# A change to a kernel

A Trainium2 kernel in Tile. Each change is traced through the code before it is run; then its result is given, and at the end why.

## The inputs

From the reference program:

~~~python
kernel_name = 'mk_gps_d2_gnn_r8_40cd40'
~~~

The reference program's inputs, by name, type and shape:

~~~text
x: float32 [1250, 512]
src: int32 [40000]
dst: int32 [40000]
edge_attr_8: float32 [40000, 8]
L0_gnn_Wq: float32 [512, 512]
L0_gnn_bq: float32 [512]
L0_gnn_Wk: float32 [512, 512]
L0_gnn_bk: float32 [512]
L0_gnn_Wv: float32 [512, 512]
L0_gnn_bv: float32 [512]
L0_gnn_Wo: float32 [512, 512]
L0_gnn_bo: float32 [512]
L0_gnn_ln_att_g: float32 [512]
L0_gnn_ln_att_b: float32 [512]
L0_gnn_ln_ff_g: float32 [512]
L0_gnn_ln_ff_b: float32 [512]
L0_gnn_W1: float32 [1024, 512]
L0_gnn_b1: float32 [1024]
L0_gnn_W2: float32 [512, 1024]
L0_gnn_b2: float32 [512]
L0_mix_Wq: float32 [512, 8, 64]
L0_mix_bq: float32 [8, 64]
L0_mix_Wk: float32 [512, 8, 64]
L0_mix_bk: float32 [8, 64]
L0_mix_Wv: float32 [512, 8, 64]
L0_mix_bv: float32 [8, 64]
L0_mix_Wo: float32 [8, 64, 512]
L0_mix_bo: float32 [512]
L0_mix_ln1_scale: float32 [512]
L0_mix_ln1_bias: float32 [512]
L0_mix_W1: float32 [512, 256]
L0_mix_b1: float32 [256]
L0_mix_W2: float32 [256, 512]
L0_mix_b2: float32 [512]
L0_mix_ln2_scale: float32 [512]
L0_mix_ln2_bias: float32 [512]
L0_ffn_ln_g: float32 [512]
L0_ffn_ln_b: float32 [512]
L0_ffn_Wq: float32 [512, 512]
L0_ffn_Wk: float32 [512, 512]
L0_ffn_Wv: float32 [512, 512]
L0_ffn_Wo: float32 [512, 512]
L0_ffn_qn_g: float32 [64]
L0_ffn_kn_g: float32 [64]
L0_ffn_gate_W: float32 [512, 8]
L0_ffn_gate_b: float32 [8]
L0_ffn_W1: float32 [8, 512, 256]
L0_ffn_b1: float32 [8, 256]
L0_ffn_W2: float32 [8, 256, 512]
L0_ffn_b2: float32 [8, 512]
L1_gnn_W_gcn: float32 [512, 512]
L1_gnn_b_gcn: float32 [512]
L1_gnn_W_dense: float32 [512, 512]
L1_gnn_b_dense: float32 [512]
L1_mix_w_qkv: float32 [1536, 512]
L1_mix_w_proj: float32 [512, 512]
L1_mix_b_proj: float32 [512]
L1_mix_w_q: float32 [8, 64]
L1_mix_w_k: float32 [8, 64]
L1_ffn_w_q: float32 [512, 512]
L1_ffn_keys: float32 [8, 256, 2, 32]
L1_ffn_weight_down_embed: float32 [8192, 512]
L1_ffn_weight_up_embed: float32 [8192, 512]
~~~

## The kernel

This version passes the check below. Parts that the changes do not touch are left out, as marked.

~~~python
import math
from contextlib import ExitStack
import numpy as np
import concourse.bass as bass
import concourse.tile as tile
from concourse import mybir
from concourse.masks import make_identity
from concourse._compat import with_exitstack
F32 = mybir.dt.float32
BF16 = mybir.dt.bfloat16
I32 = mybir.dt.int32
U32 = mybir.dt.uint32
AF = mybir.ActivationFunctionType
OP = mybir.AluOpType
# ... lines 15 to 18 left out
P = 128
N = 1250
NP = 1280
NT = NP // P
TAIL = N - (NT - 1) * P
C = 512
KC = C // P
# ... lines 26 to 41 left out
CHUNKS = ((0, 512), (512, 512), (1024, 256))
GROUPS = ((0, 4), (4, 4), (8, 2))
NEXP = 8
# ... lines 45 to 59 left out
def tile_gps_layers(ctx: ExitStack, tc: tile.TileContext, a, out):
    nc = tc.nc
    const = ctx.enter_context(tc.tile_pool(name="const", bufs=1))
# ... lines 63 to 69 left out
    def ps_tr(shape=(P, 512), name="tr"):
        return psum.tile(list(shape), F32, tag="tr", bufs=2, name=name)
    ident = const.tile([P, P], F32, name="ident")
# ... lines 73 to 78 left out
    spread = const.tile([H, KC, P], F32, name="spread")
# ... lines 80 to 96 left out
    def col(name, j=0, n=1, p0=0, p1=P):
        c0 = COLS[name][0] + j
        return cols[p0:p1, c0:c0 + n]
# ... lines 100 to 133 left out
    def transposed(dst, tiles, t, gain=None, shift=None):
        ps = ps_tr((P, KC, P))
        for c in range(KC):
            nc.tensor.transpose(ps[:, c, :], tiles[:, c * P:(c + 1) * P], ident)
        to = dst[:, :, t * P:(t + 1) * P]
# ... lines 139 to 147 left out
    def node_mm(ps, xT, t, w, n0=0, n1=C):
# ... lines 149 to 196 left out
    nc.vector.scalar_tensor_tensor(key, key, float(NP), dstf, op0=OP.mult, op1=OP.add)
# ... lines 198 to 205 left out
    for c0 in range(0, EC, P):
        cn = min(P, EC - c0)
        ps = ps_tr((P, P))
# ... lines 209 to 214 left out
    ps = ps_tr((P, P))
# ... lines 216 to 218 left out
    ps = ps_tr((P, P))
# ... lines 220 to 238 left out
    def scatter_edges():
# ... lines 240 to 266 left out
        def scatter(acc, cnt, c0, g, place):
            tot = pew.tile([P, B, CH], F32, name="tot", bufs=NB)
            nc.vector.tensor_reduce(tot[:, :g], acc[:, :g].rearrange("p c (t n) -> p c n t", t=3),
                                    axis=AX.X, op=OP.add)
# ... lines 271 to 276 left out
            for c in range(g):
# ... lines 278 to 284 left out
                cur.append(st)
            scattered.append(cur)
        even = None
        for c0 in range(0, EC, G):
# ... lines 289 to 302 left out
            if og:
# ... lines 304 to 313 left out
                nc.vector.tensor_reduce(cnt[:, :og], cnts[:, :3 if ng else 2, :og].rearrange("p k c -> p c k"),
                                        axis=AX.X, op=OP.add)
# ... lines 316 to 321 left out
    with tc.tile_pool(name="mix", bufs=1) as pm, tc.tile_pool(name="mixw", bufs=2) as pw:
# ... lines 323 to 331 left out
        xnT = pm.tile([P, KC, NP], F32, tag="a", name="xnT")
# ... lines 333 to 346 left out
        nc.vector.tensor_scalar_add(bqe, col("mix_bq", 0, 4), eps)
# ... lines 348 to 374 left out
        qpT = pm.tile([P, KC, NP], F32, tag="c", name="qpT")
        for c0, cn in CHUNKS:
# ... lines 377 to 387 left out
        hT = pm.tile([P, KC, NP], F32, tag="a", name="hT")
# ... lines 389 to 410 left out
        hid = pm.tile([P, 2, NP], F32, tag="c", name="hid")
        for c0, cn in CHUNKS:
            for m in range(2):
                ps = ps_mm()
                chan_mm(ps[:, :cn], w1, m, hT, c0, cn)
                nc.scalar.activation(hid[:, m, c0:c0 + cn], ps[:, :cn], AF.Relu, bias=col("mix_b1", m))
# ... lines 417 to 432 left out
    kT = pg.tile([P, KC, NP], F32, name="kT")
    va = pg.tile([P, NT, C], F32, name="gva")
    with tc.tile_pool(name="gqkv", bufs=2) as pq:
# ... lines 436 to 439 left out
        zT = pq.tile([P, KC, NP], F32, name="zT", bufs=1)
        for t in range(NT):
            z = pq.tile([P, C], F32, tag="z", name="z")
            norm(pq, z, xn[:, t, :], 1e-5, "lnz")
            transposed(zT, z, t, "att_g", "att_b")
# ... lines 445 to 447 left out
        for c0, cn in CHUNKS:
            for m in range(KC):
                ps = ps_mm()
                chan_mm(ps[:, :cn], wk, m, zT, c0, cn)
                nc.vector.tensor_scalar(kT[:, m, c0:c0 + cn], ps[:, :cn], col("gnn_bk", m), None, op0=OP.add)
                ps = ps_mm()
                chan_mm(ps[:, :cn], wq, m, zT, c0, cn)
                qs = pq.tile([P, 512], F32, tag="qs", name="qs", bufs=3)
                nc.scalar.activation(qs[:, :cn], ps[:, :cn], AF.Identity, bias=col("gnn_bq", m))
                nc.sync.dma_start(q_d[:, m, c0:c0 + cn], qs[:, :cn])
                pump(1)
        for t in range(NT):
            ps = ps_mm()
            node_mm(ps, zT, t, wv)
# ... lines 462 to 467 left out
        for m in range(KC):
# ... lines 469 to 471 left out
            nc.scalar.copy(qs, ps)
            nc.sync.dma_start(wgd_d[:, m, :], qs)
            pump(1)
        ps = ps_mm()
        mm(ps, [(col("gcn_b", c).to_broadcast([P, P]), wd[:, c, :]) for c in range(KC)])
# ... lines 477 to 481 left out
        nc.vector.tensor_tensor(bd, own_head, col("l1_wq", 0, 4)[:, :, None].to_broadcast([P, KC, H]), op=OP.mult)
        ps = ps_tr((P, KC, H))
        for m in range(KC):
            mm(ps[:, m, :], [(wqn[:, c, m * P:(m + 1) * P], bd[:, c, :]) for c in range(KC)])
        nc.scalar.copy(fold_q[:, :, :H], ps)
# ... lines 487 to 490 left out
    adj_v = adj[0:NKEY, :].rearrange("(s d) c -> s (d c)", d=NP)
    with (tc.tile_pool(name="gatt", bufs=1) as pa, tc.tile_pool(name="gattw", bufs=2) as pw,
          tc.tile_pool(name="gpsum", bufs=1, space=PSUM) as psum):
        tiles, scores, weights = {}, {}, {}
        def ps_one():
            return psum.tile([P, KC, P], F32, tag="one", bufs=2, name="one")
        def load_tile(t):
            sl = pw.tile([P, NP, CH], F32, tag="slab", name="slab")
# ... lines 499 to 503 left out
            tiles[t] = [sl, q]
        def count(t):
            cnt = pa.tile([P, NP], F32, name="cnt")
            nc.scalar.copy(cnt, tiles[t][0][:, :, H])
            nc.sync.dma_start(cnt_d[t * P:(t + 1) * P, :], cnt)
            nc.gpsimd.dma_start(deg_d, cnt, **({"accum_op": OP.add} if t else {}))
            none = pw.tile([P, NP], BF16, tag="none", name="none")
            tiles[t] += [none, pw.tile([P, H], F32, tag="den", name="den")]
            return cnt
        def mark(t, cnt):
            nc.vector.tensor_scalar(tiles[t][2], cnt, 0.0, -BIG, op0=OP.is_equal, op1=OP.mult)
        def score(t, m):
            q = tiles[t][1]
# ... lines 517 to 522 left out
        def maxima(t, m):
            none, sc, exs = tiles[t][2], scores.pop((t, m)), []
            low = pw.tile([P, 2], F32, tag="low", name="low")
            for e in range(2):
                ex = pw.tile([P, NP], F32, tag="ex", name="ex", bufs=6)
                nc.vector.tensor_tensor_reduce(
                    out=ex, in0=sc[e][:, :NP], in1=none, scale=-0.125, scalar=-LOWEST,
                    op0=OP.add, op1=OP.min, accum_out=low[:, e:e + 1])
                exs.append(ex)
# ... lines 532 to 537 left out
        def weigh(t, m):
            sl, den = tiles[t][0], tiles[t][3]
            exs = scores.pop((t, m))[0]
# ... lines 541 to 545 left out
        def turn(t, m, e):
            wT = pw.tile([P, NT, P], F32, tag="wT", name="wT", bufs=3)
            for d0, dn in GROUPS:
                ps = ps_one()
                for k in range(dn):
                    nc.tensor.transpose(ps[:, k, :], weights[t, m][e][:, (d0 + k) * P:(d0 + k + 1) * P], ident)
                nc.scalar.copy(wT[:, d0:d0 + dn, :], ps[:, :dn])
            weights[t, m][e] = wT
        def values(t, m):
            turned = weights.pop((t, m))
            av = ps_one()
            for d in range(NT):
                for e in range(2):
                    hd = 2 * m + e
                    nc.tensor.matmul(av[half(e), 0, :], lhsT=va[:, d, hd * D:(hd + 1) * D], rhs=turned[e][:, d, :],
                                     start=d == 0, stop=d == NT - 1)
            return av
        def keep(t, m, av):
            if m == 0:
                tiles[t].append(pw.tile([P, KC, P], F32, tag="attT", name="attT"))
            nc.scalar.copy(tiles[t][4][:, m, :], av[:, 0, :])
        def divisors(t):
            den = tiles[t][3]
            nc.vector.scalar_tensor_tensor(den, den, 0.0, den, op0=OP.is_equal, op1=OP.add)
            nc.vector.reciprocal(den, den)
            ps = ps_one()
            nc.tensor.transpose(ps[:H, 0, :], den, ident)
# ... lines 573 to 585 stand in the diff
        n = len(steps)
        def stage(i, back):
            return steps[i - back] if 0 <= i - back < n else None
        load_tile(0)
# ... lines 590 to 602 stand in the diff
                if nxt:
                    score(*nxt)
                if now:
                    exponentials(*now)
                    if now[1] == KC - 1 and now[0] + 1 < NT:
                        cnt = count(now[0] + 1)
                if turned:
                    keep(*turned, av)
                if last:
                    weigh(*last)
                    turn(*last, 0)
                if now and now[1] == KC - 1 and now[0] + 1 < NT:
                    mark(now[0] + 1, cnt)
# ... lines 616 to 622 stand in the diff
        return psum.tile(list(shape), F32, tag="acc", bufs=2, name=name)
    X = ctx.enter_context(tc.tile_pool(name="X", bufs=1)).tile([P, NT, C], F32, name="X")
    s_y = ctx.enter_context(ExitStack())
    yT = s_y.enter_context(tc.tile_pool(name="fy", bufs=1)).tile([P, KC, NP], F32, name="yT")
    s_fw = s_y.enter_context(ExitStack())
    pfw = s_fw.enter_context(tc.tile_pool(name="fw", bufs=1, side="right"))
    hmv = pfw.tile([P, NT, 2], F32, name="hmv")
    hr = pfw.tile([P, NT], F32, name="hr")
    def two_norms(pool, t0, t1):
        n = t1 - t0
        for t in range(t0, t1):
            st = pool.tile([P, 6], F32, tag="ln_st", name="lnast")
            nc.vector.bn_stats(st, X[:, t, :])
            nc.vector.bn_aggr(hmv[:, t, :], st)
        v = hmv[:, t0:t1, 1]
# ... lines 638 to 642 left out
        nc.vector.tensor_mul(hr[:, t0:t1], r1, r2)
    def node_norm(pool, t, x_t, eps, name):
# ... lines 645 to 651 left out
        nc.scalar.activation(s, w, AF.Sqrt)
        r = pool.tile([P, 2], F32, tag="nn_r", name=name + "r")
        nc.vector.reciprocal(r[:, 0:1], s)
        nc.vector.tensor_scalar(s, r[:, 0:1], r[:, 0:1], w, op0=OP.mult, op1=OP.mult)
        nc.vector.tensor_scalar(s, s, -0.5, 1.5, op0=OP.mult, op1=OP.add)
        nc.vector.tensor_scalar(r[:, 0:1], r[:, 0:1], s, None, op0=OP.mult)
# ... lines 658 to 663 stand in the diff
            attT = pw.tile([P, KC, P], F32, tag="attT", name="attT", bufs=5)
            nc.sync.dma_start(attT, att_d[:, :, t * P:(t + 1) * P])
            xb = pw.tile([P, C], F32, tag="xb", name="xb", bufs=5)
            nc.sync.dma_start(xb, xb_d[t * P:(t + 1) * P, :])
            inputs[t] = attT, xb
        def fetch_xm(t):
            inputs[t] = pw.tile([P, C], F32, tag="xm", name="xm")
            nc.sync.dma_start(inputs[t], xm_d[t * P:(t + 1) * P, :])
        def first_layer(c, m):
            c0, cn = CHUNKS[c]
            if m == 0:
                hTs[c] = pw.tile([P, 8, 512], F32, tag="hT", name="hT")
            ps = ps_mm()
            chan_mm(ps[:, :cn], w1, m, zT, c0, cn)
            nc.scalar.activation(hTs[c][:, m, :cn], ps[:, :cn], AF.Silu, bias=col("gnn_b1", m))
# ... lines 679 to 685 stand in the diff
                if t < NT:
                    attT, xb = inputs.pop(t)
                    ps = ps_mm()
                    node_mm(ps, attT, 0, wo)
                    nc.vector.tensor_tensor(X[:, t, :], ps, xb, op=OP.add)
                    if t + 5 < NT:
                        fetch(t + 5)
                    r = node_norm(pw, t, X[:, t, :], 1e-5, "lnf")
                    zs[t] = pw.tile([P, C], F32, tag="z", name="z", bufs=3)
                    nc.scalar.activation(zs[t], X[:, t, :], AF.Identity, scale=r[:, 0:1], bias=r[:, 1:2])
                if t == 3:
                    w2 = load_w(pf, "gnn_W2T", 8, C, tag="w2")
                if t > 1:
                    x = t - 2
                    z = zs.pop(x)
                    ps = ps_tr((P, KC, P))
                    for c in range(KC):
                        nc.tensor.transpose(ps[:, c, :], z[:, c * P:(c + 1) * P], ident)
                    to = zT[:, :, x * P:(x + 1) * P]
                    for c in range(KC):
                        if c % 2:
                            nc.scalar.activation(to[:, c, :], ps[:, c, :], AF.Identity, scale=col("ff_g", c),
                                                 bias=col("ff_b", c))
# ... lines 709 to 719 stand in the diff
                    if c + 1 < len(CHUNKS):
                        for m in range(8 * k // n, 8 * (k + 1) // n):
                            first_layer(c + 1, m)
                    ps = ps_mm()
                    node_mm(ps, hTs[c], k, w2)
                    nc.vector.tensor_tensor(X[:, t, :], ps, X[:, t, :], op=OP.add)
# ... lines 726 to 742 stand in the diff
    with (tc.tile_pool(name="fatt", bufs=1) as pf, tc.tile_pool(name="fattw", bufs=2) as pw,
          tc.tile_pool(name="fpsum", bufs=1, space=PSUM) as psum):
        wk, wq, wv, wo = fw
        gains = pf.tile([P, 2], F32, name="gains")
        for x, name in enumerate(("kn_g", "qn_g")):
            g0 = COLS[name][0]
# ... lines 749 to 753 left out
        nc.sync.dma_start(gw[:, :, :NEXP], a["L0_ffn_gate_W"].rearrange("(c p) o -> p c o", p=P))
        gb = rows_bc(pmw, a["L0_ffn_gate_b"], 1, NEXP, name="gb")
        eb2 = pmw.tile([P, C], F32, name="eb2", bufs=1)
        for j in range(P // HG):
            nc.sync.dma_start(eb2[j * HG:j * HG + NEXP, :], a["L0_ffn_b2"])
# ... lines 759 to 763 left out
        cmask = pf.tile([P, NP], BF16, name="cmask")
        nc.vector.memset(cmask, 0.0)
        nc.vector.tensor_scalar(cmask[:, NP - P:], diff, 0.0, -BIG, op0=OP.is_gt, op1=OP.mult)
        kT = pf.tile([P, KC, NP], F32, name="fkT")
        va = pf.tile([P, NT, C], F32, name="fva")
        prep, tiles, scores, weights = {}, {}, {}, {}
# ... lines 770 to 773 left out
        def hx(t):
            z = prep[t]["z"]
            ps = ps_one("hx")
            for c in range(KC):
                nc.tensor.transpose(ps[:, c, :], z[:, c * P:(c + 1) * P], ident)
            h = prep[t]["h"] = pw.tile([P, KC, P], F32, tag="h", name="h")
            for c in range(KC):
                if c < 2:
                    nc.scalar.activation(h[:, c, :], ps[:, c, :], AF.Identity, scale=col("hx_g", c),
                                         bias=col("hx_b", c))
                else:
                    nc.vector.tensor_scalar(h[:, c, :], ps[:, c, :], col("hx_g", c), col("hx_b", c),
# ... lines 786 to 790 left out
        def heads(t, x, w):
# ... lines 792 to 795 left out
            nc.scalar.copy(prep[t]["kq"][:, x], ps)
            nc.scalar.activation(prep[t]["sq"][:, x], prep[t]["kq"][:, x], AF.Square)
        def unit_sums(t):
            ss = prep[t]["ss"] = pw.tile([P, 2 * H], F32, tag="ss", name="ss")
            nc.vector.tensor_reduce(ss, prep[t]["sq"].rearrange("p x (h d) -> p (x h) d", h=H), axis=AX.X,
# ... lines 801 to 805 left out
        def unit_scales(t):
            w, s = prep[t].pop("ss"), prep[t].pop("root")
# ... lines 808 to 815 left out
        def turn_heads(t):
            qt = pw.tile([P, KC, P], F32, tag="qt", name="qt")
            kq = prep.pop(t)["kq"]
            for x, to in ((0, kT[:, :, t * P:(t + 1) * P]), (1, qt)):
                ps = ps_one("ut")
                for m in range(KC):
                    nc.tensor.transpose(ps[:, m, :], kq[:, x, m * P:(m + 1) * P], ident)
                nc.scalar.activation(to, ps, AF.Copy, scale=gains[:, x:x + 1])
            tiles[t] = {"q": qt}
        def blocks(t):
            return [(d0, min(512, (t + 1) * P - d0)) for d0 in range(0, (t + 1) * P, 512)]
        def score(t, m):
            scores[t, m] = []
            for d0, dn in blocks(t):
                sc = [flat(ps_one("sc")) for _ in range(2)]
                for e in range(2):
                    nc.tensor.matmul(sc[e][:, :dn], lhsT=tiles[t]["q"][half(e), m, :],
                                     rhs=kT[half(e), m, d0:d0 + dn], start=True, stop=True)
                scores[t, m].append(sc)
        def maxima(t, m):
            n = (t + 1) * P
            sc, nb = scores.pop((t, m)), len(blocks(t))
            if m == 0:
                tiles[t]["den"] = pw.tile([P, H], F32, tag="den", name="den")
            low = pw.tile([P, 2, 3], F32, tag="low", name="low")
            exs = [pw.tile([P, NP], F32, tag="ex", name="ex", bufs=4) for _ in range(2)]
            for k, (d0, dn) in enumerate(blocks(t)):
                for e in range(2):
                    nc.vector.tensor_tensor_reduce(
                        out=exs[e][:, d0:d0 + dn], in0=sc[k][e][:, :dn], in1=cmask[:, NP - n + d0:NP - n + d0 + dn],
                        scale=-0.125, scalar=-LOWEST, op0=OP.add, op1=OP.min, accum_out=low[:, e, k:k + 1])
            if nb > 1:
                least = pw.tile([P, 2], F32, tag="least", name="least")
                nc.vector.tensor_reduce(least, low[:, :, :nb], axis=AX.X, op=OP.min)
# ... lines 850 to 853 left out
        def exponentials(t, m):
            n = (t + 1) * P
            exs, low = scores.pop((t, m))
            for e in range(2):
                hd = 2 * m + e
                nc.scalar.activation(exs[e][:, :n], exs[e][:, :n], AF.Exp, bias=low[:, e:e + 1], scale=-1.0,
                                     accum_out=tiles[t]["den"][:, hd:hd + 1])
            weights[t, m] = exs
        def turn(t, m, e):
            wT = pw.tile([P, NT, P], F32, tag="wT", name="wT", bufs=3)
            for d0 in range(0, t + 1, 4):
                dn = min(4, t + 1 - d0)
                ps = ps_one()
                for k in range(dn):
                    nc.tensor.transpose(ps[:, k, :], weights[t, m][e][:, (d0 + k) * P:(d0 + k + 1) * P], ident)
                if e:
                    nc.vector.tensor_copy(wT[:, d0:d0 + dn, :], ps[:, :dn])
                else:
                    nc.scalar.copy(wT[:, d0:d0 + dn, :], ps[:, :dn])
            weights[t, m][e] = wT
        def values(t, m):
            turned = weights.pop((t, m))
            av = ps_one("av")
            for d in range(t + 1):
                for e in range(2):
                    hd = 2 * m + e
                    nc.tensor.matmul(av[half(e), 0, :], lhsT=va[:, d, hd * D:(hd + 1) * D], rhs=turned[e][:, d, :],
                                     start=d == 0, stop=d == t)
            if m == 0:
                tiles[t]["att"] = pw.tile([P, KC, P], F32, tag="attT", name="attT")
            nc.scalar.copy(tiles[t]["att"][:, m, :], av[:, 0, :])
        def divisors(t):
            den = tiles[t]["den"]
            nc.vector.reciprocal(den, den)
            ps = ps_one("den")
            nc.tensor.transpose(ps[:H, 0, :], den, ident)
            tiles[t]["rd"] = pw.tile([H, P], F32, tag="rd", name="rd")
            nc.scalar.copy(tiles[t]["rd"], ps[:H, 0, :])
        def divide(t):
            ps = ps_one("bc")
            for m in range(KC):
                nc.tensor.matmul(ps[:, m, :], lhsT=spread[:, m, :], rhs=tiles[t]["rd"], start=True, stop=True)
            bs = pf.tile([P, KC, P], F32, name="bs")
            nc.scalar.copy(bs, ps)
            nc.vector.tensor_tensor(tiles[t]["att"], tiles[t]["att"], bs, op=OP.mult)
        def output(t):
            ps = ps_one("y")
            for m in range(KC):
                chan_mm(ps[:, m, :], wo, m, tiles[t]["att"], 0, P)
            del tiles[t]
# ... lines 904 to 909 left out
        def normed(t):
            prep[t] = {"z": pw.tile([P, C], F32, tag="z", name="z")}
            nc.vector.tensor_scalar(prep[t]["z"], X[:, t, :], hmv[:, t, 0:1], hr[:, t:t + 1],
                                    op0=OP.subtract, op1=OP.mult)
        with tc.manual_schedule(engines={nc.tensor.engine, nc.vector.engine, nc.scalar.engine}):
            prep[0] = {"h": h0}
            for i in range(-6, len(steps) + 4):
                now, last, nxt = pair(i), pair(i - 1), pair(i + 1)
                due = [tile_at(i, j) for j in range(5)]
                if now:
                    maxima(*now)
                if due[3] is not None:
                    unit_sums(due[3])
                if last:
                    turn(*last, 0)
                if now:
                    exponentials(*now)
# ... lines 927 to 936 left out
                if due[3] is not None:
                    ps = projected(due[3], wv)
                    nc.scalar.copy(va[:, due[3], :], ps)
                if last:
                    turn(*last, 1)
                if due[3] is not None:
                    unit_scales(due[3])
                for k, f in ((2, divide), (3, output)):
# ... lines 945 to 949 left out
                if last:
                    values(*last)
                    if last[1] == KC - 1:
                        divisors(last[0])
# ... lines 954 to 964 left out
    pf = s_moe.enter_context(tc.tile_pool(name="moe", bufs=1))
    pw = s_moe.enter_context(tc.tile_pool(name="moew", bufs=2))
# ... lines 967 to 973 left out
    xT = pl.tile([P, KC, NP], F32, name="l1xT")
# ... lines 975 to 983 left out
    def add_loops(k):
        for x in range(2):
            own = adjT[k][:, 2 * k + x, x * P:(x + 1) * P]
            nc.gpsimd.tensor_tensor(own, own, ident, op=OP.add)
    degs = plt.tile([P, NP], F32, name="degs")
# ... lines 989 to 1002 left out
    gate = pf.tile([P, len(CHUNKS) * KC, HG], F32, name="gate")
    nc.gpsimd.memset(gate, 0.0)
    lgT = pf.tile([GR, 512], F32, name="lgT")
    nc.gpsimd.memset(lgT, 0.0)
    def gate_logits():
        ps = ps_big(name="lg")
# ... lines 1009 to 1012 left out
        for g, (c0, cn) in enumerate(CHUNKS):
            nc.scalar.copy(lgT[g * HG:(g + 1) * HG, :cn], ps[g * HG:(g + 1) * HG, :cn])
    def gates():
        ps = ps_tr((P, 4, GR))
        for j in range(4):
            nc.tensor.transpose(ps[:, j, :], lgT[:, j * P:(j + 1) * P], ident[:GR, :GR])
        own = gate[:, :, :NEXP]
        nc.vector.tensor_tensor(
            own.rearrange("p (g j) e -> p j g e", j=4), ps.rearrange("p j (g h) -> p j g h", h=HG)[:, :, :, :NEXP],
            gb[:, None, :, :].to_broadcast([P, 4, len(CHUNKS), NEXP]), op=OP.add)
        gr = pf.tile([P, len(CHUNKS) * KC], F32, name="gr")
        of_all = gr[:, :, None].to_broadcast([P, len(CHUNKS) * KC, NEXP])
        nc.vector.tensor_reduce(gr, own, axis=AX.X, op=OP.max)
        nc.vector.tensor_tensor(own, own, of_all, op=OP.subtract)
        nc.scalar.activation(own, own, AF.Exp)
        nc.vector.tensor_reduce(gr, own, axis=AX.X, op=OP.add)
        nc.vector.reciprocal(gr, gr)
        nc.vector.tensor_tensor(own, own, of_all, op=OP.mult)
    def outer_biases():
        for g, (c0, cn) in enumerate(CHUNKS):
            ps = ps_tr((P, P))
            nc.tensor.transpose(ps, gate[:, 4 * g:4 * g + 4, :].rearrange("p j h -> p (j h)"), ident)
            gT = pw.tile([P, P], F32, tag="gT", name="gT")
            nc.scalar.copy(gT, ps)
            pss = [ps_big() for _ in tiles_of(c0, cn)]
            for j in range(len(pss)):
                r = slice(j * HG, j * HG + NEXP)
                nc.tensor.matmul(pss[j], lhsT=gT[r, :], rhs=eb2[r, :], start=True, stop=True)
            for j, t in enumerate(tiles_of(c0, cn)):
                nc.vector.tensor_tensor(X[:, t, :], X[:, t, :], pss[j], op=OP.add)
    def hidden(e, c0, cn):
        w1 = experts[e][0]
        hT = pw.tile([P, 2, 512], F32, tag="hT", name="hT")
        for m in range(2):
            ps = ps_big()
            chan_mm(ps[:, :cn], w1, m, yT, c0, cn)
            nc.scalar.activation(hT[:, m, :cn], ps[:, :cn], AF.Gelu_apprx_tanh, bias=col("moe_b1", 2 * e + m))
        return hT
    def expert_out(e, hT, c0, t):
        ps = ps_big()
        node_mm(ps, hT, t - c0 // P, experts[e][1])
        nc.vector.scalar_tensor_tensor(X[:, t, :], ps, gate[:, t, e:e + 1], X[:, t, :], op0=OP.mult, op1=OP.add)
    def tiles_of(c0, cn):
        return range(c0 // P, (c0 + cn) // P)
    def degrees():
        ps = ps_tr((P, NT))
# ... lines 1059 to 1065 left out
        ps = ps_big(name="degr")
        for g, (c0, cn) in enumerate(CHUNKS):
            for t in tiles_of(c0, cn):
                nc.tensor.matmul(ps[g * HG:(g + 1) * HG, t * P - c0:(t + 1) * P - c0],
                                 lhsT=dcol[:, t:t + 1].to_broadcast([P, HG]), rhs=ident, start=True, stop=True)
        for g, (c0, cn) in enumerate(CHUNKS):
# ... lines 1072 to 1074 left out
    def chunk_stats(c0, t):
# ... lines 1076 to 1078 left out
        nc.vector.bn_stats(st, X[:, t, :])
        nc.vector.bn_aggr(chunk_mv[c0][:, t - c0 // P, :], st)
    def norm_chunk(c0, cn):
        n = cn // P
        mv = chunk_mv.pop(c0)
# ... lines 1084 to 1086 left out
        nc.vector.scalar_tensor_tensor(b[:, :n], mv[:, :n, 0], -1.0, r, op0=OP.mult, op1=OP.mult)
        for k, t in enumerate(tiles_of(c0, cn)):
            nc.scalar.activation(xs[:, t, :], X[:, t, :], AF.Identity, scale=r[:, k:k + 1], bias=b[:, k:k + 1])
    def turn_chunk(c0, cn):
        for t in tiles_of(c0, cn):
            ps = ps_tr((P, KC, P))
            for c in range(KC):
# ... lines 1094 to 1100 stand in the diff
        ps = agT[k, m]
        for t in range(t0, t1):
            nc.tensor.matmul(ps, lhsT=xs[:, t, m * P:(m + 1) * P], rhs=adjT[k][:, t, :], start=t == 0, stop=t == NT - 1)
# ... lines 1104 to 1110 stand in the diff
            nc.tensor.matmul(ps[c * HG:(c + 1) * HG, :], lhsT=v[:, c, :], rhs=w[:, c, :], start=True, stop=True)
        part = plt.tile([P, C], F32, tag="part", name="part")
        nc.scalar.copy(part, ps)
        ps = ps_tr((P, KC, H))
        for m in range(KC):
            nc.tensor.matmul(ps[:, m, :], lhsT=part[:, m * P:(m + 1) * P], rhs=to_head, start=True, stop=True)
        return ps
    class Pooling:
# ... lines 1119 to 1123 left out
        def logits(self):
# ... lines 1125 to 1130 left out
            last = len(CHUNKS) - 1
            for p, n in ((slice(0, last * HG), 512), (slice(last * HG, (last + 1) * HG), N - CHUNKS[last][0])):
                nc.vector.tensor_tensor(lg[p, :n], ps[p, :n], drow[p, :n], op=OP.mult)
            nc.vector.tensor_reduce(ms[:, 0:1], lg, axis=AX.X, op=OP.max, negate=True)
            nc.scalar.activation(lg, lg, AF.Exp, bias=ms[:, 0:1], accum_out=ms[:, 1:2])
        def turn(self):
            n = len(CHUNKS) * HG
            ps = ps_tr((P, 4, n))
            for j in range(4):
                nc.tensor.transpose(ps[:, j, :], self.lg[:, j * P:(j + 1) * P], ident[:n, :n])
# ... lines 1141 to 1145 left out
            ps = ps_tr((1, 2, n))
            for k in range(2):
                nc.tensor.transpose(ps[0:1, k, :], self.ms[:, k:k + 1], ident[:n, :n])
# ... lines 1149 to 1153 left out
            nc.vector.tensor_reduce(one, low, axis=AX.X, op=OP.min)
            nc.vector.tensor_tensor(f, one[:, :, None].to_broadcast([1, HG, len(CHUNKS)]), low, op=OP.subtract)
            nc.scalar.activation(f, f, AF.Exp)
            nc.vector.tensor_tensor(s, s, f, op=OP.mult)
            nc.vector.tensor_reduce(one, s, axis=AX.X, op=OP.add)
# ... lines 1159 to 1171 left out
        def shares(self):
            n = len(CHUNKS) * HG
            ps = ps_tr((P, 1))
# ... lines 1175 to 1180 left out
        def turn_means(self):
            n = len(CHUNKS) * HG
            ps = ps_tr((P, KC, H))
            for c in range(KC):
                nc.tensor.matmul(ps[:, c, :], lhsT=self.xp[:, c * P:(c + 1) * P], rhs=to_head[:n, :], start=True, stop=True)
            nc.scalar.copy(padded[0][:, :, :H], ps)
# ... lines 1187 to 1192 left out
    def conv_out(t, ps):
        outs[t] = ps
        x = t % 2
        for c in range(KC):
            nc.tensor.matmul(ps, lhsT=agT[t // 2][:, c, x * P:(x + 1) * P], rhs=wgd[:, c, :], start=c == 0, stop=False)
# ... lines 1198 to 1200 left out
    def add_out(t):
        nc.vector.scalar_tensor_tensor(X[:, t, :], outs.pop(t), dcol[:, t:t + 1], X[:, t, :], op0=OP.mult, op1=OP.add)
# ... lines 1203 to 1205 left out
    parts = [(e, c) for e in range(NEXP) for c in CHUNKS]
    hT = {0: hidden(0, *CHUNKS[0])}
    gate_logits()
    for i, (e, (c0, cn)) in enumerate(parts):
        if i + 1 < len(parts):
            hT[i + 1] = hidden(parts[i + 1][0], *parts[i + 1][1])
# ... lines 1212 to 1223 stand in the diff
        elif c0 == CHUNKS[-1][0] and e + 2 < NEXP:
            experts[e + 2] = load_expert(e + 2)
        if i == 3 * NEXP // 2:
            degrees()
            add_loops(0)
            add_loops(1)
# ... lines 1230 to 1232 left out
    pp = ctx.enter_context(tc.tile_pool(name="peer", bufs=1))
    wgd = pp.tile([P, KC, C], F32, name="wgd")
    nc.sync.dma_start(wgd, wgd_d)
    aggregate(0, 0, 0, 8)
    aggregate(0, 1, 0, 8)
    turn_chunk(*CHUNKS[2])
    pool_q, pool_k = Pooling(fold_q, wqt, "poolq"), Pooling(padded[2], wkt, "poolk")
    def add_biases(*ts):
        for t in ts:
            nc.vector.tensor_tensor(X[:, t, :], X[:, t, :], bsum, op=OP.add)
    pool_q.logits()
    aggregate(0, 0, 8)
    aggregate(0, 1, 8)
    aggregate(0, 2)
    pool_q.turn()
    aggregate(0, 3, 0, 5)
# ... lines 1249 to 1251 left out
    aggregate(0, 3, 5)
    load_adjacency(2)
    pool_q.turn_means()
    aggregate(1, 0, 0, 2)
    g = pool_q.project()
    nc.vector.tensor_tensor(padded[1][:, :, :H], g, col("l1_wk", 0, 4)[:, :, None].to_broadcast([P, KC, H]),
                            op=OP.mult)
    aggregate(1, 0, 2, 4)
    ps = matvec(wkn, padded[1])
    nc.scalar.copy(padded[2][:, :, :H], ps)
    aggregate(1, 0, 4, 6)
    pool_k.logits()
    aggregate(1, 0, 6)
    aggregate(1, 1)
# ... lines 1266 to 1272 left out
    aggregate(1, 2, 0, 2)
    g = pool_k.project()
    gk = plt.tile([P, KC], F32, name="gk")
    nc.vector.tensor_reduce(gk, g, axis=AX.X, op=OP.add)
# ... lines 1277 to 1281 left out
    aggregate(1, 2, 2, 6)
    for m in range(KC):
        ps = ps_big()
        mm(ps, [(wvn[:, c, m * P:(m + 1) * P], wpt[:, c, :]) for c in range(KC)])
        nc.vector.tensor_tensor(wqt[:, m, :], ps, wqt[:, m, :], op=OP.add)
    aggregate(1, 2, 6)
# ... lines 1288 to 1291 left out
    pw = ctx.enter_context(tc.tile_pool(name="peerw", bufs=2))
    wq = load_w(pp, "L1_ffn_w_q", KC, C, tag="wq")
    keys = pp.tile([P, 2, 2, NKEYS], F32, name="keys")
# ... lines 1295 to 1298 left out
    down = load_w(pp, "peer_down", KC, NKEYS, tag="down")
    up = load_w(pp, "peer_up", 2, C, tag="up")
    qscale = float(1.0 / np.sqrt(1.0 + 1e-5))
    work = [{} for _ in range(NT)]
    def stats(t):
        st = pw.tile([P, 6], F32, tag="pst", name="pst")
        nc.vector.bn_stats(st, X[:, t, :])
        mv = pw.tile([P, 2], F32, tag="pmv", name="pmv")
        nc.vector.bn_aggr(mv, st)
        w = pw.tile([P, 1], F32, tag="pw", name="pw")
        nc.vector.tensor_scalar_add(w, mv[:, 1:2], 1e-5)
        s = pw.tile([P, 1], F32, tag="ps", name="ps")
        nc.scalar.activation(s, w, AF.Sqrt)
        work[t]["norm"] = mv, w, s
    def normed(t):
        mv, w, s = work[t].pop("norm")
# ... lines 1315 to 1321 left out
        nc.scalar.activation(z, X[:, t, :], AF.Identity, scale=r[:, 0:1], bias=r[:, 1:2])
    def turn_norm(t):
        z = work[t].pop("z")
        ps = ps_tr((P, KC, P))
        for c in range(KC):
            nc.tensor.transpose(ps[:, c, :], z[:, c * P:(c + 1) * P], ident)
        zT = work[t]["zT"] = pw.tile([P, KC, P], F32, tag="zT", name="zT", bufs=1)
        nc.scalar.copy(zT, ps)
    def queries(t):
        zT = work[t].pop("zT")
        ps = ps_big((P, KC, P))
        for m in range(KC):
            chan_mm(ps[:, m, :], wq, m, zT, 0, P)
        qT = work[t]["qT"] = pw.tile([P, KC, P], F32, tag="qT", name="qT", bufs=1)
        nc.scalar.activation(qT, ps, AF.Copy, scale=qscale)
    def key_scores(t):
        qT = work[t]["qT"]
        work[t]["sim"] = []
        for i in range(2):
# ... lines 1341 to 1344 left out
            for k in range(2):
                nc.scalar.copy(sim[:, 2 * k:2 * k + 2, :], pss[k])
            work[t]["sim"].append(sim)
    def inner(t):
        qT = work[t].pop("qT")
        ps = ps_tr((P, NKEYS), name="act")
# ... lines 1351 to 1353 left out
    def choose(t, between):
# ... lines 1355 to 1357 left out
        sims = work[t].pop("sim")
        def second(hd):
            nc.vector.max_index(ix[:, hd, 8:16], v[:, hd, 8:16], rests[hd])
        for hd in range(H):
            s = sims[hd // 4][:, hd % 4, :]
            rest = pw.tile([P, NKEYS], F32, tag="rest", name="rest", bufs=3)
            rests.append(rest)
# ... lines 1365 to 1376 left out
    def sums(t):
        v, ix = work[t].pop("v"), work[t].pop("ix")
# ... lines 1379 to 1397 left out
    def take_out(t):
        sc, top = work[t]["sc"], work[t]["top"]
        for h0 in range(0, H, 2):
            for step in range(3):
                for hd in (h0, h0 + 1):
# ... lines 1403 to 1411 left out
    def softmax_sums(t):
        dt = work[t].pop("dt")
        den = work[t]["den"] = pw.tile([P, H], F32, tag="den", name="den")
        nc.vector.tensor_reduce(den, dt, axis=AX.X, op=OP.add)
        nc.vector.reciprocal(den, den)
    def rest_exponentials(t):
        sc, nm = work[t]["sc"], work[t].pop("nm")
        for hd in range(H):
            nc.scalar.activation(sc[:, hd], sc[:, hd], AF.Exp, bias=nm[:, hd:hd + 1])
    def weights(t):
        sc, ex, den, g = (work[t].pop(k) for k in ("sc", "ex", "den", "g"))
        nc.gpsimd.tensor_tensor(ex, ex, sc, op=OP.subtract)
# ... lines 1424 to 1428 left out
    def turned(x):
        ps = ps_tr((P, 2, P))
        for c in range(2):
            nc.tensor.transpose(ps[:, c, :], x[:, c * P:(c + 1) * P], ident)
        return ps
    def turn_weights(t):
        ps = turned(work[t].pop("w"))
        wT = work[t]["wT"] = pw.tile([P, 2, P], F32, tag="wT", name="wT")
        nc.scalar.copy(wT, ps)
    def output(t, late=False):
        ps = ps_big(name="up")
        node_mm(ps, work[t].pop("wT"), 0, up)
        o = pw.tile([P, C], F32, tag="o", name="o")
        if late:
            nc.vector.tensor_tensor(o, ps, X[:, t, :], op=OP.add)
        else:
            nc.scalar.copy(o, ps)
            nc.gpsimd.tensor_tensor(o, o, X[:, t, :], op=OP.add)
        n = TAIL if t == NT - 1 else P
        nc.sync.dma_start(out[t * P:t * P + n, :], o[:n])
    def last_weights(t):
        sc, ex, den = (work[t].pop(k) for k in ("sc", "ex", "den"))
        ps = ps_tr((P, 2, P), name="wsum")
        for hd in range(H):
            nc.vector.scalar_tensor_tensor(ex[:, hd], sc[:, hd], LOWEST, ex[:, hd], op0=OP.is_equal, op1=OP.mult)
            dg = pw.tile([P, P], F32, tag="dg", name="dg", bufs=2)
            nc.scalar.activation(dg, ident, AF.Copy, scale=den[:, hd:hd + 1])
            for c in range(2):
                nc.tensor.matmul(ps[:, c, :], lhsT=ex[:, hd, c * P:(c + 1) * P], rhs=dg,
                                 start=hd == 0 and c == 0, stop=hd == H - 1, skip_group_check=True)
        nc.vector.tensor_tensor(work[t]["wT"], work[t]["wT"], ps, op=OP.mult)
    def beside(k, m):
        return lambda: aggregate(k, m)
    def rest_of(t):
        def f():
            conv_out(t, ps_big(name="conv"))
            att_out(t)
            ready.append(t)
        return f
    def loaded(k):
        return lambda: load_adjacency(k)
    def looped(k):
        return lambda: add_loops(k)
    ahead = {2: [beside(2, 2), beside(2, 3)], 3: [beside(3, 0)], 4: [beside(3, 3), rest_of(6)],
             5: [beside(4, 0), beside(4, 1)], 6: [rest_of(8)]}
    behind = {1: [beside(2, 0), beside(2, 1)], 2: [rest_of(4), rest_of(5)], 3: [beside(3, 1), beside(3, 2)],
              4: [rest_of(7)], 5: [beside(4, 2), beside(4, 3)], 6: [rest_of(9)]}
    moved = {1: [looped(2), loaded(3)], 2: [looped(3), loaded(4)], 4: [looped(4)]}
    ready = []
    stats(0)
    normed(0)
    aggregate(1, 3, 0, 4)
    turn_norm(0)
    add_out(1)
    stats(1)
    aggregate(1, 3, 4, 6)
    normed(1)
    queries(0)
    turn_norm(1)
    key_scores(0)
    inner(0)
    queries(1)
    aggregate(1, 3, 6)
    key_scores(1)
    inner(1)
# ... lines 1494 to 1499 stand in the diff
            choose(cur, {4: lambda: (add_out(2), stats(2)), 6: lambda: normed(2)} if i else {})
            sums(cur)
            if i:
                turn_norm(nxt)
                add_out(3)
        elif nxt is not None:
            stats(nxt)
# ... lines 1507 to 1512 stand in the diff
        if bk is not None:
            softmax_sums(bk)
        if nxt is not None and i > 1:
            normed(nxt)
        if prv is not None:
            exponentials(prv)
# ... lines 1519 to 1533 left out
        for f in moved.get(i, []) + behind.get(i, []):
# ... lines 1535 to 1537 left out
        if ready:
            add_out(ready.pop(0))
# ... lines 1540 to 1542 left out
    ps = turned(work[t].pop("g"))
    wT = work[t]["wT"] = pw.tile([P, 2, P], F32, tag="wT", name="wT")
    nc.scalar.copy(wT, ps)
# ... lines 1546 to 1549 left out
    output(t, late=True)
    output(t - 1, late=True)
def laid_out(i):
# ... lines 1553 to 1560 left out
    cols = {
# ... lines 1562 to 1565 left out
        "gnn_b1": chan(i["L0_gnn_b1"]), "hx_g": chan(i["L0_ffn_ln_g"]), "hx_b": chan(i["L0_ffn_ln_b"]),
# ... lines 1567 to 1571 left out
    a = {
# ... lines 1573 to 1587 left out
        "L0_ffn_gate_b": np.asarray(i["L0_ffn_gate_b"]).reshape(1, NEXP),
# ... lines 1589 to 1610 left out
~~~

## The check

Each version is built for the chip and then run in the instruction-level simulator with its race detector on. The run must end, and the outputs must be finite and agree with the reference within bounds. A version can fail by a data race, a semaphore race, a deadlock, NaN or inf, wrong values, a read of memory that it has not written, or a refusal by the build. The simulator fills memory that was never written with NaN and refuses most reads of bytes that still belong to an earlier tile. Tile gives a tile its slot at its first write; tiles of one tag take their slots in the order in which the code first writes them, while other ready work may be reordered; a deadlock over slots is found when the kernel is built. The race detector takes semaphore waits and drains, with what follows from them, as order. Queue order serves between TensorE's matmuls and transposes, except in the row-tile case below; on another engine it does not order a compute instruction's write after an earlier compute instruction's read, whatever the distance. It also counts as data races, when nothing orders them, two engines on one PSUM bank and 32-partition quadrant, reads included; two matmuls from different row tiles of one tiling mode into one bank and quadrant; and two Pool instructions in which different Q7 cores both read or both write the same 16 partitions, the cores being counted from each operand's start partition. A wait on an engine's compute instruction covers its earlier compute instructions. Most reads of SBUF or PSUM bytes last written under another tensor's name are refused, padding included.

## Change 1, to the kernel above

~~~diff
--- before.py
+++ after.py
@@ -573,13 +573,15 @@
             rd = pw.tile([H, P], F32, tag="rd", name="rd")
             nc.scalar.copy(rd, ps[:H, 0, :])
             tiles[t].append(rd)
-        def finish(t):
-            attT, rd = tiles.pop(t)[4:]
+        def spread_divisors(t):
             ps = ps_one()
             for m in range(KC):
-                nc.tensor.matmul(ps[:, m, :], lhsT=spread[:, m, :], rhs=rd, start=True, stop=True)
+                nc.tensor.matmul(ps[:, m, :], lhsT=spread[:, m, :], rhs=tiles[t][5], start=True, stop=True)
             bs = pa.tile([P, KC, P], F32, name="bs")
             nc.scalar.copy(bs, ps)
+            tiles[t].append(bs)
+        def divide(t):
+            attT, rd, bs = tiles.pop(t)[4:]
             nc.vector.tensor_tensor(attT, attT, bs, op=OP.mult)
             nc.sync.dma_start(att_d[:, :, t * P:(t + 1) * P], attT)
         steps = [(t, m) for t in range(NT) for m in range(KC)]
@@ -590,13 +592,15 @@
         with tc.manual_schedule(engines={nc.tensor.engine, nc.vector.engine, nc.scalar.engine}):
             mark(0, count(0))
             score(*steps[0])
-            for i in range(n + 3):
-                now, last, turned, gone = (stage(i, b) for b in range(4))
+            for i in range(n + 4):
+                now, last, turned, gone, done = (stage(i, b) for b in range(5))
                 nxt = stage(i, -1)
                 if now:
                     maxima(*now)
                     if now[1] == 0 and now[0] + 1 < NT:
                         load_tile(now[0] + 1)
+                if done and done[1] == KC - 1:
+                    divide(done[0])
                 if turned:
                     turn(*turned, 1)
                     av = values(*turned)
@@ -616,7 +620,7 @@
                 if last and last[1] == KC - 1:
                     divisors(last[0])
                 if gone and gone[1] == KC - 1:
-                    finish(gone[0])
+                    spread_divisors(gone[0])
     s_gkv.close()
     psum = s_psum.enter_context(tc.tile_pool(name="psum2", bufs=1, space=PSUM))
     def ps_acc(shape=(P, 512), name="acc"):
@@ -658,6 +662,7 @@
         nc.vector.tensor_scalar(r[:, 1:2], mv[:, 0:1], r[:, 0:1], -1.0, op0=OP.mult, op1=OP.mult)
         return r
     with tc.tile_pool(name="gff", bufs=1) as pf, tc.tile_pool(name="gffw", bufs=2) as pw:
+        zT = pf.tile([P, KC, NP], F32, name="zT2")
         wo = load_w(pf, "gnn_WoT", KC, C)
         inputs, zs = {}, {}
         def fetch(t):
@@ -679,7 +684,6 @@
         for t in range(5):
             fetch(t)
         w1 = load_w(pf, "gnn_W1T", KC, 1024, tag="w1")
-        zT = pf.tile([P, KC, NP], F32, name="zT2")
         hTs, early = {}, {}
         with tc.manual_schedule(engines={nc.tensor.engine, nc.vector.engine, nc.scalar.engine}):
             for t in range(NT + 2):
@@ -709,11 +713,12 @@
                         else:
                             nc.vector.tensor_scalar(to[:, c, :], ps[:, c, :], col("ff_g", c), col("ff_b", c),
                                                     op0=OP.mult, op1=OP.add)
+                if t >= NT - 2:
+                    for m in range(2 * (t - NT + 2), 2 * (t - NT + 3)):
+                        first_layer(0, m)
             fw = [load_w(pfw, f"L0_ffn_W{x}", KC, C, tag="fw" + x) for x in "kqvo"]
             fetch_xm(0)
             fetch_xm(1)
-            for m in range(8):
-                first_layer(0, m)
             for c, (c0, cn) in enumerate(CHUNKS):
                 n = cn // P
                 for k, t in enumerate(range(c0 // P, c0 // P + n)):
@@ -726,17 +731,19 @@
                     nc.vector.tensor_tensor(X[:, t, :], X[:, t, :], inputs.pop(t), op=OP.add)
                     if t + 2 < NT:
                         fetch_xm(t + 2)
-                if c == 1:
-                    z = pw.tile([P, C], F32, tag="z", name="z", bufs=3)
-                    nc.vector.tensor_scalar(z, X[:, 0, :], hmv[:, 0, 0:1], hr[:, 0:1], op0=OP.subtract, op1=OP.mult)
+                    if t == 4:
+                        z = pw.tile([P, C], F32, tag="z", name="z", bufs=3)
+                        nc.vector.tensor_scalar(z, X[:, 0, :], hmv[:, 0, 0:1], hr[:, 0:1], op0=OP.subtract,
+                                                op1=OP.mult)
+                    if t == 6:
+                        h0 = pfw.tile([P, KC, P], F32, name="h0")
+                        ps = ps_tr((P, KC, P))
+                        for m in range(KC):
+                            nc.tensor.transpose(ps[:, m, :], z[:, m * P:(m + 1) * P], ident)
+                        for m in range(KC):
+                            nc.vector.tensor_scalar(h0[:, m, :], ps[:, m, :], col("hx_g", m), col("hx_b", m),
+                                                    op0=OP.mult, op1=OP.add)
                 two_norms(pw, c0 // P, (c0 + cn) // P)
-                if c == 1:
-                    h0 = pfw.tile([P, KC, P], F32, name="h0")
-                    ps = ps_tr((P, KC, P))
-                    for k in range(KC):
-                        nc.tensor.transpose(ps[:, k, :], z[:, k * P:(k + 1) * P], ident)
-                        nc.vector.tensor_scalar(h0[:, k, :], ps[:, k, :], col("hx_g", k), col("hx_b", k),
-                                                op0=OP.mult, op1=OP.add)
     s_psum.close()
     s_mw = ctx.enter_context(ExitStack())
     pmw = s_mw.enter_context(tc.tile_pool(name="moe0", bufs=2))
@@ -1094,7 +1101,7 @@
                 nc.tensor.transpose(ps[:, c, :], xs[:, t, c * P:(c + 1) * P], ident)
             nc.scalar.copy(xT[:, :, t * P:(t + 1) * P], ps)
             nc.scalar.activation(xs[:, t, :], xs[:, t, :], AF.Copy, scale=dsq[:, t:t + 1])
-    agT = {}
+    agT, copies, late_copies = {}, [], []
     def aggregate(k, m, t0=0, t1=NT):
         if t0 == 0:
             agT[k, m] = ps_big((P, 2 * P), name="ag")
@@ -1104,7 +1111,9 @@
         if t1 == NT:
             if k not in agT:
                 agT[k] = pp.tile([P, KC, 2 * P], F32, tag="agT", name="agT", bufs=2)
-            nc.scalar.copy(agT[k][:, m, :], agT.pop((k, m)))
+            copies.append(lambda: nc.scalar.copy(agT[k][:, m, :], agT.pop((k, m))))
+            if not late_copies:
+                copies.pop()()
     def matvec(w, v):
         ps = ps_big(name="vec")
         for c in range(KC):
@@ -1212,12 +1221,12 @@
         if i == 0:
             gates()
             outer_biases()
-        if e == NEXP - 1 and c0:
-            turn_chunk(*parts[i - 1][1])
         for t in tiles_of(c0, cn):
             expert_out(e, hT[i], c0, t)
             if e == NEXP - 1:
                 chunk_stats(c0, t)
+                if c0 and t == c0 // P + 1:
+                    turn_chunk(*parts[i - 1][1])
         del hT[i]
         if e == NEXP - 1:
             norm_chunk(c0, cn)
@@ -1494,6 +1503,7 @@
     rest_of(2)()
     rest_of(3)()
     ready.clear()
+    late_copies.append(True)
     for i in range(NT + 1):
         nxt, cur, prv, bk, old = (t if 0 <= t < NT else None for t in (i + 1, i, i - 1, i - 2, i - 3))
         if i < 2:
@@ -1507,6 +1517,8 @@
         if bk is not None:
             top_exponentials(bk)
             rest_exponentials(bk)
+        while copies:
+            copies.pop(0)()
         if prv is not None:
             for hd in range(H):
                 largest(prv, hd)
~~~

### Trace

1. Hunks, in the diff's order.
- `finish` splits into `spread_divisors` (PSUM tag "one", `bs` in `pa`, appended to `tiles[t]`) and `divide` (`attT`, `bs`, DMA to `att_d`).
- The loop becomes `range(n + 4)` with a fifth stage, `done`.
- `zT` of `pf` is created earlier.
- `first_layer(0, m)` moves into the tile loop for `t >= NT - 2`.
- `z` moves to `t == 4` and `h0` to `t == 6`. The transposes into one `ps_tr` now come before all four vector reads.
- `aggregate` queues its PSUM-to-SBUF copy in `copies`, and runs it at once only while `late_copies` is empty.
- `turn_chunk` moves behind the second `expert_out` of the next chunk.
- `late_copies.append(True)` goes before the last loop, and `while copies` goes inside it.

2. Indices of `tiles[t]`. `load_tile` gives `[sl, q]`, `count` adds `none, den`, `keep(t, 0)` adds `attT` at index 4, and `divisors` adds `rd` at 5. With `n = 40`, `keep(t, 0)` runs at i = 4t+2, `keep(t, 3)` at 4t+5, `divisors` at 4t+4, `spread_divisors` at 4t+6 and `divide` at 4t+7. `pop(t)[4:]` has three items, as the unpacking wants. For t = 9, `divide` falls at i = 43, the last value of `range(44)`.

3. Does `bs`, with one slot, block? `bs(t)` is written at 4t+6 and read at 4t+7, and `bs(t+1)` is written at 4t+10. All three engines are held in code order, and the read comes before the next write. `attT` has two slots: `attT(t+2)` is first written at 4t+10, after the read and DMA issue at 4t+7. No cycle arises here. The multiply has two SBUF inputs, both starting at partition 0, so the quadrant rule does not bite.

4. `first_layer(0, m)`. The trips t = 8, 9, 10, 11 give m = 0,1; 2,3; 4,5; 6,7, which is eight in all. It reads `zT` columns 0 to 511, which are tiles x = 0..3, written at t = 2..5. `w1` and `hTs` are set before the loop. `hTs[0]` takes the first of the two "hT" slots. `hTs[2]` is begun during c = 1, after the four `node_mm` reads of `hTs[0]`. The earlier `zT` call changes no size or name, and its first write is still the one at t = 2.

5. `z` and `h0`. At t = 4, `two_norms(pw, 0, 4)` has already written `hmv[:, 0, :]` and `hr[:, 0:1]`, and `X[:, 0, :]` had its last addition at t = 0. `z` is read at t = 6 with no other tile of tag "z" in between. The inner variable is `m`, so `k` of the enumeration survives. Finishing all transposes before the vector reads leaves fewer PE and DVE meetings in the bank. This place closes with `two_norms` at the end of c = 0.

6. `turn_chunk`. For c0 = 512 it runs at t = 5 on chunk 0, and for c0 = 1024 at t = 9 on chunk 1. In both cases `norm_chunk` of that chunk ran in the previous part. `degrees()` ran at i = 12, long before i = 22, so the factors it supplies are not affected. `aggregate(0, 0, 0, 8)` comes after both turned chunks, and `turn_chunk(*CHUNKS[2])` is unchanged.

7. The lambda in `aggregate`. Do `k` and `m` bind late to wrong values? They are parameters of one call and are not reassigned in it, so each lambda has its own pair. `agT[k]` is created outside the lambda at the first finished m. Before `late_copies` is filled, `copies.pop()()` performs the copy at once, so agT[0] and agT[1] are complete for `rest_of(2)` and `rest_of(3)`.

8. Once `late_copies` is non-empty, the only emission of the copy is `while copies: copies.pop(0)()`. It stands after `rest_exponentials(bk)` and before `largest`. The names `copies` and `late_copies` are born in this diff, so no left-out line can drain them. Which products are still queued when `conv_out` reads them? It reads `agT[t // 2][:, c, x * P:(x + 1) * P]` for all c = 0..3.

9. By hand, i = 1: `behind[1]` runs (2,0) and (2,1), and both copies are queued. i = 2: the flush writes `agT[2][:, 0:2, :]`. `ahead[2]` then queues (2,2) and (2,3), and `behind[2]` runs `rest_of(4)`. The lines that run `ahead` are left out. From the loop head to the flush every line is printed and none mentions `ahead`, so its use comes after the flush of its trip. The earlier version needed (2,2) and (2,3) done before `rest_of(4)`. If `ahead[2]` runs in trip 2, it therefore runs between the flush and `behind`.

10. In that case `conv_out(4, ...)` is traced with `agT[2][:, 2, :]` and `agT[2][:, 3, :]` unwritten. Their copies come only at the flush of trip 3. Tile derives its waits from accesses already traced, so this matmul gets no dependence on a later write, and the later copy is ordered behind the read instead. The tile does have a slot, through m = 0 and 1. With `bufs=2` it is agT[0]'s slot, so the bytes hold data written under another tensor's name, which the check refuses to read.

11. Does this hinge on the unseen placement? `ahead[4] = [beside(3, 3), rest_of(6)]` is a second instance. `beside(3, 3)` queues its copy, and `rest_of(6)` follows in the same list and reads `agT[3][:, 3, :]`. A flush between them would need the list to be split over two trips, and the flush is the only drain. By contrast, `rest_of(8)` in `ahead[6]` comes after the flush of trip 6, which covers `behind[5]`, so that pair would be sound.

12. Slots of `ps_big`. A deferred copy keeps its PSUM bank through `conv_out` and perhaps `output`. The buffer count and the other users in trips 2 to 4 are left out, so a slot cycle at build can be neither shown nor excluded.

13. Weighing. The attention split, the first-layer move, `h0` and `turn_chunk` all close. The deferred copy does not: the reads of `agT[2]` chunks 2 and 3 by `conv_out(4)` precede their writes in program order, on every schedule, under the only plausible placement of `ahead`. The likely first sign is a refused read of bytes still belonging to agT[0]. A deadlock over PSUM slots at build is the lesser alternative.

Verdict before the run: it reads memory that it has not written, or goes out of bounds (chance of passing: 5 in 100).

### Result

The version read memory that it had not written, or went out of bounds.

~~~text
RuntimeError: Attempt to read data for sbuf tensor agT_15656 (id: 2500) accessed memory that's potentially conflicting with
  - agT_14999 (line 1113, id: 2412)
~~~

## Trying a fix

Steps 9 to 11 found it: `conv_out` reads `agT` chunks whose copies are still queued. The message's `agT_15656` (id 2500) is likely `agT[2]`, over `agT_14999` (id 2412), both made at line 1113. `rest_of` must drain `copies` before `conv_out`, which also covers `rest_of(6)`.

~~~diff
--- before.py
+++ after.py
@@ -1471,4 +1471,6 @@
     def rest_of(t):
         def f():
+            while copies:
+                copies.pop(0)()
             conv_out(t, ps_big(name="conv"))
             att_out(t)
~~~

Every printed `rest_of` now traces all queued copies before its matmuls, so tiles 4 to 9 read chunks already written, and the matmuls wait for them. Other copies still wait for the later flush. PSUM slots are released no later than in the version that built, so a slot deadlock is unlikely. The remaining risk is a second fault in the other moved parts, which the stopped run could have hidden. Chance of passing: 88 in 100.

The patched version passed the check.

The run confirms that draining `copies` in `rest_of` before `conv_out` cures the fault; the patched version was not run on a chip. Given that `ahead` likely runs after the flush, only the copies of (2,2), (2,3) and (3,3) are issued before the next flush, and their readers need them at that point, so no needless order is added. The other late copies keep the flush in the loop. No further printed place needs mending, and no run tested the other hunks alone.

## Why change 1 failed

The deciding rule is the check's: most reads of bytes that still belong to an earlier tile are refused, and this matmul's read is one of them. Tile cannot help, because it orders a read only after writes already traced. Before the change, `aggregate` issued each copy with its last matmul, so every chunk was written before `conv_out`. A chip would be harmed too: by the code, the matmul would use old aggregates, because the right copies are issued after it.

The trace in hindsight. The verdict before the run was right. Steps 8 to 10 decided it. Steps 9 and 10 rest on left-out lines for the place where `ahead` runs, and say so; the result agrees with that placement. The second instance in step 11, `beside(3, 3)` before `rest_of(6)`, is mended by the same drain, since `rest_of(6)` empties the queue before it reads. Step 12's doubt over a slot cycle is settled for both versions: the failing one built and reached a simulated read, and the patched version passed. The closures in steps 2 to 6 are supported by the patched version, which leaves those parts as the change made them.

To carry over. When a copy inside a shared helper is put off to a queue, list every caller and find, trip by trip, a drain between each queued write and its first reader, including a reader that follows in the same trip or the same list.
